# A change to a kernel

A Trainium2 kernel in Tile for eight cores. Each change is traced through the code before it is run; then its result is given, and at the end why.

## The inputs

From the reference program:

~~~python
kernel_name = 'mk_adaln_d1_jaxref_r8_cb75fe'
~~~

The reference program's inputs, by name, type and shape, before any split over the cores:

~~~text
L0_attn_hidden_states: bfloat16 [16, 256, 128]
L0_attn_in_proj_w: bfloat16 [128, 512]
L0_attn_conv_w: bfloat16 [256, 4]
L0_attn_conv_b: bfloat16 [256]
L0_attn_x_proj_w: bfloat16 [256, 96]
L0_attn_dt_proj_w: bfloat16 [64, 256]
L0_attn_dt_proj_b: bfloat16 [256]
L0_attn_dt_ln_w: bfloat16 [64]
L0_attn_b_ln_w: bfloat16 [16]
L0_attn_c_ln_w: bfloat16 [16]
L0_attn_A_log: bfloat16 [256, 16]
L0_attn_D_skip: bfloat16 [256]
L0_attn_out_proj_w: bfloat16 [256, 128]
L0_attn_input_ln_w: bfloat16 [128]
L0_attn_pre_moe_ln_w: bfloat16 [128]
L0_attn_gate_w: bfloat16 [128, 512]
L0_attn_up_w: bfloat16 [128, 512]
L0_attn_down_w: bfloat16 [512, 128]
L0_ffn_w1s: bfloat16 [128, 512]
L0_ffn_w2s: bfloat16 [128, 512]
L0_ffn_w3s: bfloat16 [512, 128]
L0_ffn_W1: bfloat16 [8, 128, 512]
L0_ffn_W2: bfloat16 [8, 128, 512]
L0_ffn_W3: bfloat16 [8, 512, 128]
L0_ffn_Wg: bfloat16 [128, 8]
L0_c: bfloat16 [16, 128]
L0_wmod: bfloat16 [128, 768]
~~~

## The kernel

This version passes the check below. Parts that the changes do not touch are left out, as marked.

~~~python
import concourse.bass as bass
import concourse.tile as tile
from concourse import mybir
F32 = mybir.dt.float32
F32R = mybir.dt.float32r
F16 = mybir.dt.float16
BF16 = mybir.dt.bfloat16
AF = mybir.ActivationFunctionType
ALU = mybir.AluOpType
NB = 2
T = 256
P = 128
NS = 16
BIG = 1.0e36
LEAD = 7
def input_shard_spec():
    ax = ("core_a", "core_b", "hbm")
    return {
        "L0_attn_hidden_states": (ax, None, None),
        "L0_c": (ax, None),
    }
def kernel(tc, ins, outs):
    nc = tc.nc
    with tc.sbuf_pool(name="const", bufs=1) as cp, \
            tc.sbuf_pool(name="work", bufs=2) as wp, \
            tc.sbuf_pool(name="scan", bufs=3) as sp, \
            tc.psum_pool(name="pm", bufs=2) as pm, \
            tc.psum_pool(name="pd", bufs=2) as pd, \
            tc.psum_pool(name="pb", bufs=2) as pb, \
            tc.psum_pool(name="pacc", bufs=2) as pacc:
        body(tc, nc, ins, outs, cp, wp, sp, pm, pd, pb, pacc)
def body(tc, nc, ins, outs, cp, wp, sp, pm, pd, pb, pacc):
    V, S, G, PE, SY = nc.vector, nc.scalar, nc.gpsimd, nc.tensor, nc.sync
    A = lambda n: ins["L0_attn_" + n]
    Fi = lambda n: ins["L0_ffn_" + n]
    out = outs[0]
    LNEXP = "natural_log_exp_and_others"
    def ctile(shape, dt, name):
        return cp.tile(shape, dt, name=name)
    def mm(shape=None, dt=F32):
        return pm.tile(shape or [P, 512], dt, tag="mm", name="mm")
    col = lambda a: a.rearrange("(p o) -> p o", o=1)
    x_tok = ctile([P, NB, 2 * P], BF16, "x_tok")
    win = ctile([P, 512], BF16, "win")
    vecs = ctile([P, 8], BF16, "vecs")
    cT = ctile([P, NB], BF16, "cT")
    wmod = wp.tile([P, 768], BF16, tag="zt", name="wmod", bufs=1)
    cw = ctile([P, 2, 4], BF16, "cw")
    alog = ctile([P, 2, NS], BF16, "alog")
    xpw = ctile([P, 2, 96], BF16, "xpw")
    dtw0 = ctile([64, 256], BF16, "dtw0")
    brow0 = ctile([1, 256], BF16, "brow0")
    wout0 = ctile([P, 2, P], BF16, "wout0")
    wg0 = ctile([P, 512], BF16, "wg0")
    wu0 = ctile([P, 512], BF16, "wu0")
    wd0 = ctile([P, 4, P], BF16, "wd0")
    wgate0 = ctile([P, 8], BF16, "wgate0")
    W1 = ctile([P, 9 * 512], BF16, "W1")
    W2 = ctile([P, 9 * 512], BF16, "W2")
    W3 = ctile([P, 9 * 512], BF16, "W3")
    V.memset(vecs[:], 0.0)
    SY.dma_start(out=x_tok[:], in_=A("hidden_states")[:, :, :].rearrange("b (p j) h -> p b (j h)", j=2))
    S.dma_start(out=cT[:], in_=ins["L0_c"][:, :].rearrange("b d -> d b"))
    S.preload_act_table_set(LNEXP)
    SY.dma_start(out=wmod[:], in_=ins["L0_wmod"][:, :])
    SY.dma_start(out=win[:], in_=A("in_proj_w")[:, :])
    SY.dma_start(out=cw[:], in_=A("conv_w")[:, :].rearrange("(c p) k -> p c k", p=P))
# ... lines 68 to 82 left out
    SY.dma_start(out=wgate0[:], in_=Fi("Wg")[:, :])
    SY.dma_start(out=W3[:, 4096:4608].rearrange("p (c m) -> p c m", c=4), in_=Fi("w3s")[:, :].rearrange("(c p) m -> p c m", p=P))
    SY.dma_start(out=W1[:, 4096:4608], in_=Fi("w1s")[:, :])
    SY.dma_start(out=W2[:, 4096:4608], in_=Fi("w2s")[:, :])
    SY.dma_start(out=W1[:, 0:4096].rearrange("p (e i) -> p e i", e=8), in_=Fi("W1")[:, :, :].rearrange("e h i -> h e i"))
    SY.dma_start(out=W2[:, 0:4096].rearrange("p (e i) -> p e i", e=8), in_=Fi("W2")[:, :, :].rearrange("e h i -> h e i"))
    SY.dma_start(out=W3[:, 0:4096].rearrange("p (e c m) -> p e c m", e=8, c=4),
                 in_=Fi("W3")[:, :, :].rearrange("e (c p) m -> p e c m", p=P))
    def diag(out_ap, in_ap, n):
        G.affine_select(out=out_ap, in_=in_ap, pattern=[[0, n], [-1, P]], compare_op=ALU.is_equal,
                        fill=0.0, base=0, channel_multiplier=1)
    def rsq(src, eps, name):
        l = wp.tile([P, T], F32, tag="rsl", name=name + "l")
        S.activation(out=l[:], in_=src, func=AF.Ln, bias=eps[:])
        r = wp.tile([P, T], F32, tag="rsr", name=name + "r")
        S.activation(out=r[:], in_=l[:], func=AF.Exp, scale=-0.5)
        return r
    recv = ctile([P, NB, 8, T], BF16, "recv")
    send = ctile([P, NB, T], BF16, "send")
# ... lines 102 to 108 left out
    wmod32 = wp.tile([P, 768], F32, tag="PT", name="wmod32", bufs=1)
    identh = ctile([P, P], F16, "identh")
    onesr = ctile([P, T], F32R, "onesr")
    vec32 = ctile([P, 8], F32, "vec32")
# ... lines 113 to 123 left out
    dD = ctile([P, 2, P], F32R, "dD")
    ones16 = ctile([P, P], F16, "ones16")
    sel = ctile([P, NS, P], F16, "sel")
    wout = ctile([P, 2, P], F32R, "wout")
    wg = ctile([P, 512], F32R, "wg")
# ... lines 129 to 131 left out
    identf = ctile([P, P], F32, "identf")
    tri = ctile([P, P], F16, "tri")
    iotaS = ctile([P, 768], F16, "iotaS")
    iota8 = ctile([P, 8], F32, "iota8")
    thr = ctile([P, 3], F32, "thr")
# ... lines 137 to 144 left out
    hns = [ctile([P, T + 4], F32R, "hn%d" % b) for b in range(NB)]
    st = [dict() for _ in range(NB)]
    zeros = ctile([P, T], BF16, "zeros")
    keep = {}
    def warm(n):
        for _ in range(n):
            PE.matmul(keep["o"], lhsT=zeros[:, 0:P], rhs=zeros[:], start=keep["start"], stop=True, skip_group_check=True)
    def setup_first():
        V.memset(zeros[:], 0.0)
        keep.update(o=pacc.tile([P, T], F32, tag="yp", name="keep")[:], start=True)
# ... lines 155 to 162 left out
        for b in range(NB):
            V.memset(hns[b][:, 0:4].bitcast(F32), 0.0)
        V.tensor_scalar(out=cent32[:], in0=identb[:], scalar1=-1.0 / P, scalar2=None, op0=ALU.add)
        V.tensor_copy(out=centb[:], in_=cent32[:])
        G.tensor_copy(out=wmod32[:, 0:256], in_=wmod[:, 0:256])
        G.affine_select(out=sel[:], in_=ones16[:].unsqueeze(1).to_broadcast([P, NS, P]),
                        pattern=[[-1, NS], [0, P]], compare_op=ALU.is_equal, fill=0.0, base=-96,
                        channel_multiplier=1)
    def setup_mod():
        S.activation(out=ec[:], in_=cT[:], func=AF.Exp, scale=-1.0)
        S.activation(out=ec[:], in_=ec[:], func=AF.Ln, bias=1.0)
        S.activation(out=ec[:], in_=ec[:], func=AF.Exp, scale=-1.0)
        V.tensor_tensor(out=sc[:], in0=ec[:], in1=cT[:], op=ALU.mult)
    def mod_part(ks):
        pmod = mm([P, len(ks), NB])
        for i, k in enumerate(ks):
            PE.matmul(pmod[:, i, :], lhsT=wmod32[:, k * P:(k + 1) * P], rhs=sc[:], start=True, stop=True)
        yield
        for i, k in enumerate(ks):
            if k in (1, 4):
                V.tensor_scalar(out=mod[:, k, :], in0=pmod[:, i, :], scalar1=1.0, scalar2=None, op0=ALU.add)
            else:
                V.tensor_copy(out=mod[:, k, :], in_=pmod[:, i, :])
        yield
    def setup_wk():
        V.tensor_copy(out=vec32[:, 0:1], in_=vecs[:, 0:1])
        for h in range(2):
            if h:
                yield
            pw = pd.tile([P, 2, 256], F32, tag="pd", name="pw")
# ... lines 193 to 200 left out
        yield
        V.tensor_scalar(out=Wz[:], in0=win[:, 256:512], scalar1=lnw, scalar2=None, op0=ALU.mult)
    def setup_an():
        S.activation(out=aneg[:], in_=alog[:], func=AF.Exp)
        G.tensor_scalar(out=aneg[:], in0=aneg[:], scalar1=-1.0, scalar2=None, op0=ALU.mult)
        an2 = aneg[:].rearrange("p c n -> p (c n)")
        for i in range(0, 32, 8):
            diag(dA[:, i:i + 8, :], an2[:, i:i + 8].unsqueeze(2).to_broadcast([P, 8, P]), 8)
# ... lines 209 to 225 left out
    def setup_late():
# ... lines 227 to 246 left out
        for b in range(NB):
            gw = wp.tile([P, 8], F32, tag="gw", name="gw")
# ... lines 249 to 260 left out
    def setup_pool():
        G.affine_select(out=identf[:], in_=onesf[:], pattern=[[-1, P]], compare_op=ALU.is_equal, fill=0.0,
                        base=0, channel_multiplier=1)
        G.affine_select(out=tri[:], in_=ones16[:], pattern=[[1, P]], compare_op=ALU.is_gt, fill=0.0,
                        base=0, channel_multiplier=-1)
        G.iota(iotaS[:], pattern=[[1, 768]], base=0, channel_multiplier=0, allow_small_or_imprecise_dtypes=True)
        G.iota(iota8[:], pattern=[[1, 8]], base=0, channel_multiplier=0, allow_small_or_imprecise_dtypes=True)
        G.iota(thr[:], pattern=[[64, 3]], base=64, channel_multiplier=0, allow_small_or_imprecise_dtypes=True)
        G.iota(ce[:], pattern=[[-64, 8]], base=448, channel_multiplier=0, allow_small_or_imprecise_dtypes=True)
    def pre_a(b):
        d = st[b]
        pt = mm([P, T])
        for j in range(2):
            PE.matmul(pt[:, j::2], lhsT=x_tok[:, b, j * P:(j + 1) * P], rhs=identb[:], start=True, stop=True)
        xT = ctile([P, T], BF16, "xT%d" % b)
        S.copy(out=xT[:], in_=pt[:])
        yield
        pxc = pb.tile([P, T], F32, tag="pb", name="pxc")
        PE.matmul(pxc[:], lhsT=centb[:], rhs=xT[:], start=True, stop=True)
        sq = wp.tile([P, T], F32R, tag="sq", name="sq")
        S.activation(out=sq[:], in_=pxc[:], func=AF.Square)
        yield
        pv = mm([P, T])
        PE.matmul(pv[:], lhsT=meanr[:], rhs=sq[:], start=True, stop=True)
        r = rsq(pv[:], epsln, "ln1")
        yield
        h0 = wp.tile([P, T], F32, tag="h0", name="h0")
        V.scalar_tensor_tensor(out=h0[:], in0=pxc[:], scalar=mod[:, 1, b:b + 1], in1=r[:], op0=ALU.mult, op1=ALU.mult)
        sq2 = wp.tile([P, T], F32R, tag="sq", name="sq2")
        S.activation(out=sq2[:], in_=h0[:], func=AF.Square, bias=mod[:, 0, b:b + 1])
        d["h0"] = h0
        yield
        pv2 = mm([P, T])
        PE.matmul(pv2[:], lhsT=meanr[:], rhs=sq2[:], start=True, stop=True)
        r2 = rsq(pv2[:], epsr, "rms1")
# ... lines 296 to 300 left out
    def make_hT(b):
        d = st[b]
        d["hT"] = ctile([P, T], F32, "hT%d" % b)
        G.tensor_scalar(out=d["hT"][:], in0=d["h0"][:], scalar1=mod[:, 0, b:b + 1], scalar2=None, op0=ALU.add)
    def in_proj(b):
        d = st[b]
        pxs = mm([P, 2, T]) if b else pd.tile([P, 2, T], F32, tag="pd", name="pxs")
        for c in range(2):
            for k in range(4):
                PE.matmul(pxs[:, c, :], lhsT=Wk[:, k, c * P:(c + 1) * P], rhs=d["hn"][:, k + 1:k + 1 + T],
                          start=(k == 0), stop=(k == 3))
        d["pxs"] = pxs
    def x_silu(b):
        d = st[b]
        xs = ctile([P, 2, T], F32R, "xs%d" % b)
        for c in range(2):
            S.activation(out=xs[:, c, :], in_=d["pxs"][:, c, :], func=AF.Silu, bias=vec32[:, 5 + c:6 + c])
        d["xs"] = xs
    def z_proj(b):
        pz = mm([P, 2, T]) if b else pd.tile([P, 2, T], F32, tag="pd", name="pz")
        for c in range(2):
            PE.matmul(pz[:, c, :], lhsT=Wz[:, c * P:(c + 1) * P], rhs=st[b]["hn"][:, 4:T + 4], start=True, stop=True)
        st[b]["pz"] = pz
    def z_silu(b):
        zs = ctile([P, 2, T], F32, "zs%d" % b)
        S.activation(out=zs[:], in_=st[b]["pz"][:], func=AF.Silu)
        st[b]["zs"] = zs
    def sigm(t):
        S.activation(out=t, in_=t, func=AF.Ln, bias=1.0)
        S.activation(out=t, in_=t, func=AF.Exp, scale=-1.0)
    def pre_b1():
        d = st[1]
        in_proj(1)
        xs = ctile([P, 2, T], F32R, "xs1")
        e = wp.tile([P, 2, T], F32, tag="sgg", name="ex")
        for c in range(2):
            S.activation(out=e[:, c, :], in_=d["pxs"][:, c, :], func=AF.Exp, scale=-1.0, bias=ncb[:, c:c + 1])
        yield
        yield
# ... lines 340 to 343 left out
        for c in range(2):
            V.scalar_tensor_tensor(out=xs[:, c, :], in0=d["pxs"][:, c, :], scalar=vec32[:, 5 + c:6 + c], in1=e[:, c, :],
                                   op0=ALU.add, op1=ALU.mult)
        d["xs"] = xs
        yield
        x_proj(1)
        yield
        yield
    def pre_z1():
        d = st[1]
        z_proj(1)
        e = wp.tile([P, 2, T], F32, tag="sgg", name="ez")
        S.activation(out=e[:], in_=d["pz"][:], func=AF.Exp, scale=-1.0)
        yield
        yield
# ... lines 359 to 366 left out
    def x_proj(b):
        d = st[b]
        pp = pacc.tile([P, T], F32, tag="yp", name="pp")
        for c in range(2):
            PE.matmul(pp[:], lhsT=xw[:, c, :], rhs=d["xs"][:, c, :], start=(c == 0), stop=(c == 1))
        sq3 = wp.tile([P, T], F32R, tag="sq", name="sq3")
        S.activation(out=sq3[:], in_=pp[:], func=AF.Square)
        d.update(pp=pp, sq3=sq3)
    def pre_c(b):
        d = st[b]
        pv3 = mm([P, T])
        PE.matmul(pv3[:], lhsT=blk[:], rhs=d["sq3"][:], start=True, stop=True)
        r3 = rsq(pv3[:], epsr, "rms2")
# ... lines 380 to 383 left out
        pn = wp.tile([P, T], F32R, tag="pn", name="pn", bufs=1)
        V.scalar_tensor_tensor(out=pn[:], in0=d["pp"][:], scalar=catw, in1=r3[:], op0=ALU.mult, op1=ALU.mult)
        pnh = ctile([P, T], F16, "pnh%d" % b)
        V.tensor_copy(out=pnh[:], in_=pn[:])
        d["pnh"] = pnh
        dt = ctile([P, 2, T], F32R, "dt%d" % b)
        uT = ctile([P, 2, 2, P], F16, "uT%d" % b)
        d.update(dt=dt, uT=uT, dB={}, a={}, Cb={}, pn=pn)
        yield
    def pre_dt(b, cs):
        d = st[b]
        while "pn" not in d:
            yield
            yield
        pn, pnh, dt, uT = d["pn"], d["pnh"], d["dt"], d["uT"]
        for c in cs:
            pdt = mm([P, T])
            PE.matmul(pdt[:], lhsT=dtw[:, c * P:(c + 1) * P], rhs=pn[:], start=True, stop=False)
            PE.matmul(pdt[:], lhsT=brow[:, c * P:(c + 1) * P], rhs=onesr[:], start=False, stop=True)
            if c == 0:
                pbt = pm.tile([P, 2, P], F16, tag="mm", name="pbt")
                for j in range(2):
                    PE.transpose(pbt[:, j, :], pnh[:, j * P:(j + 1) * P], identh[:])
            sgd = wp.tile([P, T], F32, tag="sgd", name="sgd")
            S.activation(out=sgd[:], in_=pdt[:], func=AF.Abs)
            S.activation(out=sgd[:], in_=sgd[:], func=AF.Exp, scale=-1.0)
            S.activation(out=sgd[:], in_=sgd[:], func=AF.Ln, bias=1.0)
            yield
            if c == 0:
                BT = wp.tile([P, 2, NS], F16, tag="BT", name="BT")
# ... lines 414 to 417 left out
            u = wp.tile([P, T], F16, tag="u", name="u")
            V.scalar_tensor_tensor(out=dt[:, c, :], in0=pdt[:], scalar=0.0, in1=sgd[:], op0=ALU.max, op1=ALU.add)
            V.tensor_tensor(out=u[:], in0=dt[:, c, :], in1=d["xs"][:, c, :], op=ALU.mult)
            V.memset(dt[:, c, 0:1].bitcast(F32), BIG)
            yield
            put = pm.tile([P, 2, P], F16, tag="mm", name="put")
            for j in range(2):
                PE.transpose(put[:, j, :], u[:, j * P:(j + 1) * P], identh[:])
            S.copy(out=uT[:, :, c, :], in_=put[:])
            d["ready"] = c
            yield
            yield
    def build_dB(b, i):
        d = st[b]
        q, j = divmod(i, 2)
        t = sp.tile([P, 4, P], F16, tag="dB", bufs=14, name="dB")
        col = d["BT"][:, j, q * 4:(q + 1) * 4].unsqueeze(2).to_broadcast([P, 4, P])
        diag(t[:], col, 4)
        d["dB"][q, j] = t
    def front(b, u):
        d = st[b]
        c, q = divmod(u, 8)
        pa = pd.tile([P, 2, T], F32, tag="pd", name="pa")
        for i in range(2):
            PE.matmul(pa[:, i, :], lhsT=dA[:, c * NS + q * 2 + i, :], rhs=d["dt"][:, c, :], start=True, stop=True)
        a = sp.tile([P, 2 * T], F32, tag="a", bufs=LEAD + 2, name="a")
        S.activation(out=a[:], in_=pa[:].rearrange("p n t -> p (n t)"), func=AF.Exp)
        d["a"][u] = a
        if c == 0:
            pc = pd.tile([P, 2, T], F32, tag="pd", name="pc")
            for i in range(2):
                PE.matmul(pc[:, i, :], lhsT=sel[:, q * 2 + i, :], rhs=d["pnh"][:], start=True, stop=True)
            Cb = sp.tile([P, 2, T], F16, tag="Cb", bufs=10, name="Cb")
            S.copy(out=Cb[:], in_=pc[:])
            d["Cb"][q] = Cb
    def drive(b, u):
        d = st[b]
        c, q = divmod(u, 8)
        pbb = pb.tile([P, 2, T], F32, tag="pb", name="pbb")
        for j in range(2):
            PE.matmul(pbb[:, :, j * P:(j + 1) * P], lhsT=d["uT"][:, j, c, :],
                      rhs=d["dB"][q // 2, j][:, (q % 2) * 2:(q % 2) * 2 + 2, :], start=True, stop=True)
        d["pbb", u] = pbb
    def scan(b, u):
        d = st[b]
        q = u % 8
        hs = sp.tile([P, 2 * T], F16, tag="hs", bufs=4, name="hs")
        V.tensor_tensor_scan(out=hs[:], data0=d["a"][u][:], data1=d["pbb", u][:].rearrange("p n t -> p (n t)"), initial=0.0,
                             op0=ALU.mult, op1=ALU.add)
        hc = sp.tile([P, 2, T], F16, tag="hc", bufs=4, name="hc")
        eng = V if (u == 15 and b == 1) or (b == 0 and u % 4 == 3) else G
        eng.tensor_tensor(out=hc[:], in0=hs[:].rearrange("p (n t) -> p n t", n=2), in1=d["Cb"][q][:], op=ALU.mult)
        d["hc", u] = hc
    def collect(b, u):
        d = st[b]
        c, q = divmod(u, 8)
        if u == 0:
            d["yp"] = pacc.tile([P, 2, T], F32, tag="yp", name="yp")
            d["y2"] = ctile([P, 2, T], F32R, "y2%d" % b)
        yp, hc = d["yp"], d["hc", u]
        if q == 0:
            PE.matmul(yp[:, c, :], lhsT=dD[:, c, :], rhs=d["xs"][:, c, :], start=True, stop=False, skip_group_check=True)
        for i in range(2):
            PE.matmul(yp[:, c, :], lhsT=identh[:], rhs=hc[:, i, :], start=False, stop=(q == 7 and i == 1), skip_group_check=True)
    def gate(b, c):
        d = st[b]
        V.tensor_tensor(out=d["y2"][:, c, :], in0=d["yp"][:, c, :], in1=d["zs"][:, c, :], op=ALU.mult)
    def ff(b):
        d = st[b]
        fh = d["yp"][:, 0, :]
        ft = d["yp"][:, 1, :].rearrange("p (j h) -> p j h", j=2)
        d["fh"] = fh
        def acc(o, l, r, start=False, stop=False):
            PE.matmul(o, lhsT=l, rhs=r, start=start, stop=stop, skip_group_check=True)
        fpool, ftag = (pb, "pb") if b else (pm, "mm")
        def bank(shape):
            return fpool.tile(shape, F32, tag=ftag, name="fbank")
        def hot(n):
            if b:
                warm(n)
        acc(fh, identf[:], d["hT"][:])
        yield
        y2 = d["y2"]
        for c in range(2):
            acc(fh, wout[:, c, :], y2[:, c, :])
        sq = wp.tile([P, T], F32R, tag="sq", name="sq")
        S.activation(out=sq[:], in_=fh, func=AF.Square)
        hot(3)
        yield
        yield
        pv = bank([P, T])
        PE.matmul(pv[:], lhsT=meanr[:], rhs=sq[:], start=True, stop=True)
        r = rsq(pv[:], epsr, "rms3")
        hot(8)
        yield
        hn = wp.tile([P, T], F32R, tag="hn2", name="hn2", bufs=1)
        V.tensor_tensor(out=hn[:], in0=fh, in1=r[:], op=ALU.mult)
        act = wp.tile([P, 4, T], F32R, tag="act", name="act", bufs=1)
        yield
        def ffn(w):
            res = []
            for q in range(2):
                pg = bank([P, 2, T])
                for i in range(2):
                    k = q * 2 + i
                    PE.matmul(pg[:, i, :], lhsT=w[:, k * P:(k + 1) * P], rhs=hn[:], start=True, stop=True)
                res.append(pg)
            return res
        S.preload_act_table_set("silu_and_others")
        pgs = ffn(wg)
        sgs = []
        for q in range(2):
            sgg = wp.tile([P, 2, T], F32, tag="sgg", name="sgg")
            S.activation(out=sgg[:], in_=pgs[q][:], func=AF.Silu)
            sgs.append(sgg)
        S.preload_act_table_set("gelu_and_others" if b else LNEXP)
        hot(4)
        yield
        yield
        pus = ffn(wu)
        hot(3)
        yield
        for q in range(2):
            V.tensor_tensor(out=act[:, q * 2:q * 2 + 2, :], in0=pus[q][:], in1=sgs[q][:], op=ALU.mult)
        yield
        for k in range(4):
            acc(fh, wd[:, k, :], act[:, k, :])
        hot(3)
        yield
        x1 = wp.tile([P, T], F32, tag="x1", name="x1", bufs=1)
        V.scalar_tensor_tensor(out=x1[:], in0=fh, scalar=mod[:, 2, b:b + 1], in1=d["xT"][:], op0=ALU.mult, op1=ALU.add)
        yield
        pl = bank([P, 2, 8])
        for j in range(2):
            acc(ft[:, j, :], x1[:, j::2], identf[:], start=(j == 0))
        for j in range(2):
            PE.matmul(pl[:, j, :], lhsT=x1[:, j::2], rhs=wgp[b][:], start=True, stop=True)
        hot(6)
        yield
        bs = wp.tile([P, 2, 6], F32, tag="bs", name="bs")
        ba = wp.tile([P, 2, 2], F32, tag="ba", name="ba")
        for j in range(2):
            V.bn_stats(out=bs[:, j, :], in_=ft[:, j, :])
        for j in range(2):
            V.bn_aggr(out=ba[:, j, :], in_=bs[:, j, :])
        ve = wp.tile([P, 2], F32, tag="ve", name="ve")
        V.tensor_scalar(out=ve[:], in0=ba[:, :, 1], scalar1=1e-5, scalar2=None, op0=ALU.add)
        r2 = wp.tile([P, 2], F32, tag="r2", name="r2")
        G.tensor_tensor(out=r2[:], in0=ve[:], in1=mhalf[:], op=ALU.pow)
        yield
        yield
        lg = wp.tile([P, 2, 8], F32, tag="lg", name="lg")
        mx = wp.tile([P, 2, 8], F32, tag="mx", name="mx")
        ix = wp.tile([P, 2, 8], mybir.dt.uint32, tag="ix", name="ix")
        xh = wp.tile([P, 2, P], F16, tag="xh", name="xh")
# ... lines 573 to 577 left out
        ixf = wp.tile([P, 2, 1], F32, tag="ixf", name="ixf")
        V.tensor_copy(out=ixf[:], in_=ix[:, :, 0:1])
        V.tensor_scalar(out=xh[:, 0, :], in0=ft[:, 0, :], scalar1=ba[:, 0, 0:1], scalar2=r2[:, 0:1],
                        op0=ALU.subtract, op1=ALU.mult)
        oh = wp.tile([P, 2, 8], F16, tag="oh", name="oh")
        V.tensor_tensor(out=oh[:], in0=iota8[:].unsqueeze(1).to_broadcast([P, 2, 8]), in1=ixf[:].to_broadcast([P, 2, 8]),
                        op=ALU.is_equal)
        V.tensor_scalar(out=xh[:, 1, :], in0=ft[:, 1, :], scalar1=ba[:, 1, 0:1], scalar2=r2[:, 1:2],
                        op0=ALU.subtract, op1=ALU.mult)
        d.update(xh=xh, acc=acc, ft=ft)
        yield
        pr = bank([P, 3, 8])
# ... lines 590 to 595 left out
        gtt = wp.tile([P, 8, 3], F32, tag="gtt", name="gtt")
        V.tensor_tensor(out=gtt[:], in0=pr[:, 2, :].unsqueeze(2).to_broadcast([P, 8, 3]),
                        in1=thr[:].unsqueeze(1).to_broadcast([P, 8, 3]), op=ALU.is_gt)
        t1 = wp.tile([P, 2, 8], F32, tag="t1", name="t1")
        V.tensor_tensor(out=t1[:], in0=pr[:, 0:2, :], in1=oh[:], op=ALU.mult)
        nbk = wp.tile([P, 8, 1], F32, tag="nbk", name="nbk")
        V.tensor_reduce(out=nbk[:], in_=gtt[:], axis=mybir.AxisListType.X, op=ALU.add)
        nb2 = nbk[:].rearrange("p e o -> p (e o)")
        rk = wp.tile([P, 2, 1], F32, tag="rk", name="rk")
        V.tensor_reduce(out=rk[:], in_=t1[:], axis=mybir.AxisListType.X, op=ALU.add)
        inc = wp.tile([P, 8], F32, tag="inc", name="inc")
        V.tensor_tensor_scan(out=inc[:], data0=ones8[:], data1=nb2, initial=0.0, op0=ALU.mult, op1=ALU.add)
        if b == 0:
            yield
            yield
        dl = wp.tile([P, 8], F32, tag="dl", name="dl")
        V.tensor_tensor(out=dl[:], in0=inc[:], in1=nb2, op=ALU.subtract)
        t3 = wp.tile([P, 2, 1], F32, tag="t3", name="t3")
        V.scalar_tensor_tensor(out=t3[:], in0=ixf[:], scalar=64.0, in1=rk[:], op0=ALU.mult, op1=ALU.add)
        V.scalar_tensor_tensor(out=dl[:], in0=dl[:], scalar=64.0, in1=ce[:], op0=ALU.mult, op1=ALU.add)
        le = wp.tile([P, 3, 8], F32, tag="le", name="le")
        V.tensor_tensor(out=le[:], in0=inc[:].unsqueeze(1).to_broadcast([P, 3, 8]),
                        in1=iota8[:, 0:3].unsqueeze(2).to_broadcast([P, 3, 8]), op=ALU.is_le)
        t2 = wp.tile([P, 2, 8], F32, tag="t2", name="t2")
        V.tensor_tensor(out=t2[:], in0=oh[:], in1=dl[:].unsqueeze(1).to_broadcast([P, 2, 8]), op=ALU.mult)
        ef = wp.tile([P, 3], F32, tag="ef", name="ef")
        V.tensor_reduce(out=ef[:].unsqueeze(2), in_=le[:], axis=mybir.AxisListType.X, op=ALU.add)
        dd = wp.tile([P, 2, 1], F32, tag="dd", name="dd")
        V.tensor_reduce(out=dd[:], in_=t2[:], axis=mybir.AxisListType.X, op=ALU.add)
        ei = wp.tile([P, 3], mybir.dt.int32, tag="ei", name="ei")
        V.tensor_scalar(out=ei[:], in0=ef[:], scalar1=7.0, scalar2=None, op0=ALU.min)
        if b == 0:
            yield
            yield
        V.scalar_tensor_tensor(out=dd[:], in0=rk[:], scalar=64.0, in1=dd[:], op0=ALU.is_ge, op1=ALU.mult)
        pos = wp.tile([P, 2, 1], F32, tag="pos", name="pos")
        V.tensor_tensor(out=pos[:], in0=t3[:], in1=dd[:], op=ALU.add)
        Pm = wp.tile([P, 2, 768], F16, tag="Pm", name="Pm")
        for j in range(2):
            V.tensor_scalar(out=Pm[:, j, :], in0=iotaS[:], scalar1=pos[:, j, :], scalar2=None, op0=ALU.is_equal)
        d.update(Pm=Pm, ei=ei)
        yield
    def moe_shared(b):
        d = st[b]
        acc, ft, xh = d["acc"], d["ft"], d["xh"]
        g2, sb, gb = mod[:, 4, b:b + 1], mod[:, 3, b:b + 1], mod[:, 5, b:b + 1]
        pxt = mm([P, T])
        for j in range(2):
            PE.matmul(pxt[:, j * P:(j + 1) * P], lhsT=xh[:, j, :], rhs=identh[:], start=True, stop=True)
        h2 = wp.tile([P, T], F16, tag="h2", name="h2", bufs=1)
        S.activation(out=h2[:], in_=pxt[:], func=AF.Identity, scale=g2, bias=sb)
        yield
        yield
        gs = wp.tile([P, 4, T], BF16, tag="gs", name="gs", bufs=1)
        for q in range(2):
            p1 = pd.tile([P, 2, T], F32, tag="pd", name="p1")
            for i in range(2):
                k = 4096 + (q * 2 + i) * P
                PE.matmul(p1[:, i, :], lhsT=W1[:, k:k + P], rhs=h2[:], start=True, stop=True)
            ge = wp.tile([P, 2, T], F16, tag="ge", name="ge")
            S.activation(out=ge[:], in_=p1[:], func=AF.Gelu)
            p2 = pd.tile([P, 2, T], F32, tag="pd", name="p2")
            for i in range(2):
                k = 4096 + (q * 2 + i) * P
                PE.matmul(p2[:, i, :], lhsT=W2[:, k:k + P], rhs=h2[:], start=True, stop=True)
            yield
            V.tensor_tensor(out=gs[:, q * 2:q * 2 + 2, :], in0=p2[:], in1=ge[:], op=ALU.mult)
            yield
        pzs = mm([P, T])
        for k in range(4):
            PE.matmul(pzs[:], lhsT=W3[:, 4096 + k * P:4096 + (k + 1) * P], rhs=gs[:, k, :], start=(k == 0), stop=(k == 3))
        zsT = wp.tile([P, T], F16, tag="zsT", name="zsT", bufs=1)
        S.activation(out=zsT[:], in_=pzs[:], func=AF.Copy, scale=gb)
        yield
        yield
        for j in range(2):
            acc(ft[:, j, :], zsT[:, j * P:(j + 1) * P], identh[:])
        yield
        yield
    def moe_permute(b):
        d = st[b]
        xh, Pm = d["xh"], d["Pm"]
        g2, sb = mod[:, 4, b:b + 1], mod[:, 3, b:b + 1]
        _, d["eid"] = nc.values_load_multi_w_load_instructions(
            d["ei"][0:1, :], engines=[mybir.EngineType.PE], min_val=0, max_val=7,
            skip_runtime_bounds_check_because="the count of experts is clamped to 7 when it is written")
        xs = wp.tile([P, 704], F16, tag="xsl", name="xsl", bufs=1)
        for lo, hi in ((512, 704), (0, 512)):
            ps = mm([P, hi - lo])
            for j in range(2):
                PE.matmul(ps[:], lhsT=xh[:, j, :], rhs=Pm[:, j, lo:hi], start=(j == 0), stop=(j == 1))
            S.activation(out=xs[:, lo:hi], in_=ps[:], func=AF.Identity, scale=g2, bias=sb)
        d["xs2"] = xs
        zt = wp.tile([P, 768], F16, tag="zt", name="zt", bufs=1)
        G.memset(zt[:, 704:768], 0.0)
        d["zt"] = zt
        yield
        yield
    def moe_experts(b):
        d = st[b]
        acc, ft, Pm, xs, zt, eid = d["acc"], d["ft"], d["Pm"], d["xs2"], d["zt"], d["eid"]
        gb = mod[:, 5, b:b + 1]
        PT = wp.tile([P, 6, T], F16, tag="PT", name="PT", bufs=1)
        z = wp.tile([P, 6, P], F16, tag="z", name="z", bufs=1)
        zp = {}
        gus = {}
        order = (8, 9, 10, 0, 1, 2, 3, 4, 5, 6, 7)
        def wsl(e, W, k):
            return W[:, e * 512 + k * P:e * 512 + (k + 1) * P] if e < 8 else W[:, bass.ds(eid[e - 8] * 512 + k * P, P)]
        def third(e):
            if e in (8, 0, 4):
                zp["t"] = mm([P, 256])
            o = (e % 4) * 64
            for k in range(4):
                PE.matmul(zp["t"][:, o:o + 64], lhsT=wsl(e, W3, k), rhs=gus[e][:, k, :], start=(k == 0), stop=(k == 3))
            if e in (10, 3, 7):
                lo, n = {10: (512, 192), 3: (0, 256), 7: (256, 256)}[e]
                S.activation(out=zt[:, lo:lo + n], in_=zp["t"][:, 0:n], func=AF.Copy, scale=gb)
        def back1(s0):
            pz = mm([P, 2, P], F16)
            for s in range(2):
                PE.transpose(pz[:, s, :], zt[:, (s0 + s) * P:(s0 + s + 1) * P], identh[:])
            return pz
        def back2(s0, pz):
            V.tensor_copy(out=z[:, s0:s0 + 2, :], in_=pz[:])
        def back3(s0, stop=False):
            for s in range(s0, s0 + 2):
                for j in range(2):
                    acc(ft[:, j, :], PT[:, s, j * P:(j + 1) * P], z[:, s, :], stop=(stop and s == s0 + 1 and j == 1))
        pks, ges = {}, {}
        ppt = None
        pz = None
        def finish(i):
            e = order[i]
            gus[e] = wp.tile([P, 4, 64], F16, tag="gu", name="gu", bufs=4)
            V.tensor_tensor(out=gus[e][:], in0=pks[i][:, 1, :, :], in1=ges[i][:], op=ALU.mult)
        for i, e in enumerate(order):
            xe = xs[:, e * 64:(e + 1) * 64]
            pool, tag = (pb, "pb") if b and i % 4 >= 2 else (pd, "pd")
            pk = pool.tile([P, 2, 4, 64], F32, tag=tag, name="pk")
            for m, W in enumerate((W1, W2)):
                for k in range(4):
                    PE.matmul(pk[:, m, k, :], lhsT=wsl(e, W, k), rhs=xe, start=True, stop=True)
            ge = wp.tile([P, 4, 64], F16, tag="ge2", name="ge2", bufs=3)
            S.activation(out=ge[:], in_=pk[:, 0, :, :], func=AF.Gelu)
            pks[i], ges[i] = pk, ge
            if i >= 2:
                third(order[i - 2])
            if i in (1, 4):
                h = 1 if i == 1 else 0
                ppt = mm([P, 3, T], F16)
                for s in range(3):
                    for j in range(2):
                        PE.transpose(ppt[:, s, j * P:(j + 1) * P], Pm[:, j, (h * 3 + s) * P:(h * 3 + s + 1) * P], identh[:])
            if i == 6:
                pz = back1(4)
# ... lines 752 to 760 left out
            if i in (1, 4):
                h = 1 if i == 1 else 0
                V.tensor_copy(out=PT[:, h * 3:h * 3 + 3, :], in_=ppt[:])
            if i == 6:
# ... lines 765 to 779 left out
        yield
    def chain(*gens):
        for g in gens:
            yield from g
    def take(g, n=1):
        for _ in range(n):
            if next(g, 0) == 0:
                return False
        return True
    with tc.manual_schedule(engines={mybir.EngineType.Activation, mybir.EngineType.PE, mybir.EngineType.DVE, mybir.EngineType.Pool}):
        setup_first()
        p0, p1, wk, late = pre_a(0), pre_a(1), setup_wk(), setup_late()
        take(p0)
        take(p1)
        warm(1)
        take(p0)
        take(p1)
        setup_mod()
        warm(1)
        take(p0)
        warm(2)
        for _ in mod_part((0, 1)):
            pass
        take(p1)
        setup_an()
        take(p0)
        take(p1)
        take(wk)
        warm(2)
        take(p0)
        take(wk)
        take(p1)
        S.preload_act_table_set("silu_and_others")
        warm(3)
        take(p0)
        in_proj(0)
        take(wk)
        take(p1)
        G.tensor_copy(out=wmod32[:, 256:768], in_=wmod[:, 256:768])
        make_hT(0)
        make_hT(1)
# ... lines 821 to 828 left out
        take(late)
        c0 = chain(pre_c(0), pre_dt(0, (0,)))
        take(c0)
        take(late)
# ... lines 833 to 843 left out
        front(0, 1)
        nf, nb = 2, 0
        first = chain(pre_b1(), pre_c(1), pre_dt(1, (0,)))
        others = chain(pre_dt(0, (1,)), pre_z1(), pre_dt(1, (1,)), late)
        ff0 = ff(0)
        m0 = None
        def can_front():
            return nf < min(32, g + LEAD + 1) and st[nf // 16].get("ready", -1) >= nf % 16 // 8
        def fill():
            nonlocal m0
            if g < 16:
                if g >= 1:
                    take(first)
                take(others)
                return
            if g == 16:
                for _ in first:
                    pass
                for _ in others:
                    pass
                return
            if not take(ff0) and nf == 32:
                if m0 is None:
                    S.preload_act_table_set("gelu_and_others")
                    m0 = chain(moe_permute(0), moe_shared(0), moe_experts(0))
                take(m0)
        for g in range(32):
            if g + 1 < 32:
                drive(*divmod(g + 1, 16))
            early = nf - g < 4
            if early and can_front():
                front(*divmod(nf, 16))
                nf += 1
            if not early:
                fill()
                if can_front():
                    front(*divmod(nf, 16))
                    nf += 1
            if g >= 2 and g != 17:
                collect(*divmod(g - 2, 16))
            if g == 16:
                collect(0, 15)
            if g in (11, 27):
                if g == 27:
                    f1 = ff(1)
                take(f1 if g == 27 else ff0)
            if early:
                fill()
# ... lines 892 to 894 left out
            if g == 16:
                gate(0, 1)
            while "BT" in st[1] and nb < min(8, (g - 8) * 2):
                build_dB(1, nb)
                nb += 1
            fill()
            if nf % 16 >= 8 and can_front():
                front(*divmod(nf, 16))
                nf += 1
        collect(1, 14)
        collect(1, 15)
        gate(1, 1)
        keep.update(o=st[0]["fh"], start=False)
        for _ in ff0:
            pass
        S.preload_act_table_set(LNEXP)
        if m0 is None:
            m0 = chain(moe_permute(0), moe_shared(0), moe_experts(0))
        take(f1, 6)
        s1 = None
        while take(f1):
            take(m0, 2)
            if s1 is None and "xh" in st[1]:
                s1 = moe_shared(1)
        for _ in m0:
            pass
        take(s1, 3)
        for _ in moe_permute(1):
            pass
        take(s1)
        e1 = moe_experts(1)
        take(e1, 2)
        take(s1)
        take(e1, 2)
        take(s1)
        take(e1, 2)
        take(s1)
        take(e1, 2)
        for _ in s1:
            pass
        for _ in e1:
            pass
    with tc.collective(replica_groups=[list(range(8))], shared_outs=[recv[:]], sems=2) as cc:
        for b in range(NB):
# ... lines 939 to 943 left out
~~~

## The check

Each version is built for the chip and then run in the instruction-level simulator with its race detector on. The run must end, and the outputs must be finite and agree with the reference within bounds. A version can fail by a data race, a semaphore race, a deadlock, NaN or inf, wrong values, a read of memory that it has not written, or a refusal by the build. The simulator fills memory that was never written with NaN and refuses most reads of bytes that still belong to an earlier tile. Tile gives a tile its slot at its first write; tiles of one tag take their slots in the order in which the code first writes them, while other ready work may be reordered; a deadlock over slots is found when the kernel is built.

## Change 1, to the kernel above

~~~diff
--- before.py
+++ after.py
@@ -502,13 +502,13 @@
             acc(fh, wout[:, c, :], y2[:, c, :])
         sq = wp.tile([P, T], F32R, tag="sq", name="sq")
         S.activation(out=sq[:], in_=fh, func=AF.Square)
-        hot(3)
+        hot(2)
         yield
         yield
         pv = bank([P, T])
         PE.matmul(pv[:], lhsT=meanr[:], rhs=sq[:], start=True, stop=True)
         r = rsq(pv[:], epsr, "rms3")
-        hot(8)
+        hot(5)
         yield
         hn = wp.tile([P, T], F32R, tag="hn2", name="hn2", bufs=1)
         V.tensor_tensor(out=hn[:], in0=fh, in1=r[:], op=ALU.mult)
@@ -531,18 +531,16 @@
             S.activation(out=sgg[:], in_=pgs[q][:], func=AF.Silu)
             sgs.append(sgg)
         S.preload_act_table_set("gelu_and_others" if b else LNEXP)
-        hot(4)
+        hot(2)
         yield
         yield
         pus = ffn(wu)
-        hot(3)
         yield
         for q in range(2):
             V.tensor_tensor(out=act[:, q * 2:q * 2 + 2, :], in0=pus[q][:], in1=sgs[q][:], op=ALU.mult)
         yield
         for k in range(4):
             acc(fh, wd[:, k, :], act[:, k, :])
-        hot(3)
         yield
         x1 = wp.tile([P, T], F32, tag="x1", name="x1", bufs=1)
         V.scalar_tensor_tensor(out=x1[:], in0=fh, scalar=mod[:, 2, b:b + 1], in1=d["xT"][:], op0=ALU.mult, op1=ALU.add)
@@ -552,7 +550,6 @@
             acc(ft[:, j, :], x1[:, j::2], identf[:], start=(j == 0))
         for j in range(2):
             PE.matmul(pl[:, j, :], lhsT=x1[:, j::2], rhs=wgp[b][:], start=True, stop=True)
-        hot(6)
         yield
         bs = wp.tile([P, 2, 6], F32, tag="bs", name="bs")
         ba = wp.tile([P, 2, 2], F32, tag="ba", name="ba")
@@ -605,9 +602,7 @@
         V.tensor_reduce(out=rk[:], in_=t1[:], axis=mybir.AxisListType.X, op=ALU.add)
         inc = wp.tile([P, 8], F32, tag="inc", name="inc")
         V.tensor_tensor_scan(out=inc[:], data0=ones8[:], data1=nb2, initial=0.0, op0=ALU.mult, op1=ALU.add)
-        if b == 0:
-            yield
-            yield
+        yield
         dl = wp.tile([P, 8], F32, tag="dl", name="dl")
         V.tensor_tensor(out=dl[:], in0=inc[:], in1=nb2, op=ALU.subtract)
         t3 = wp.tile([P, 2, 1], F32, tag="t3", name="t3")
@@ -624,9 +619,7 @@
         V.tensor_reduce(out=dd[:], in_=t2[:], axis=mybir.AxisListType.X, op=ALU.add)
         ei = wp.tile([P, 3], mybir.dt.int32, tag="ei", name="ei")
         V.tensor_scalar(out=ei[:], in0=ef[:], scalar1=7.0, scalar2=None, op0=ALU.min)
-        if b == 0:
-            yield
-            yield
+        yield
         V.scalar_tensor_tensor(out=dd[:], in0=rk[:], scalar=64.0, in1=dd[:], op0=ALU.is_ge, op1=ALU.mult)
         pos = wp.tile([P, 2, 1], F32, tag="pos", name="pos")
         V.tensor_tensor(out=pos[:], in0=t3[:], in1=dd[:], op=ALU.add)
@@ -639,7 +632,10 @@
         d = st[b]
         acc, ft, xh = d["acc"], d["ft"], d["xh"]
         g2, sb, gb = mod[:, 4, b:b + 1], mod[:, 3, b:b + 1], mod[:, 5, b:b + 1]
-        pxt = mm([P, T])
+        spool, stag = (pb, "pb") if b else (pd, "pd")
+        def sbank(shape):
+            return spool.tile(shape, F32, tag=stag, name="sbank")
+        pxt = sbank([P, T])
         for j in range(2):
             PE.matmul(pxt[:, j * P:(j + 1) * P], lhsT=xh[:, j, :], rhs=identh[:], start=True, stop=True)
         h2 = wp.tile([P, T], F16, tag="h2", name="h2", bufs=1)
@@ -648,20 +644,20 @@
         yield
         gs = wp.tile([P, 4, T], BF16, tag="gs", name="gs", bufs=1)
         for q in range(2):
-            p1 = pd.tile([P, 2, T], F32, tag="pd", name="p1")
+            p1 = sbank([P, 2, T])
             for i in range(2):
                 k = 4096 + (q * 2 + i) * P
                 PE.matmul(p1[:, i, :], lhsT=W1[:, k:k + P], rhs=h2[:], start=True, stop=True)
             ge = wp.tile([P, 2, T], F16, tag="ge", name="ge")
             S.activation(out=ge[:], in_=p1[:], func=AF.Gelu)
-            p2 = pd.tile([P, 2, T], F32, tag="pd", name="p2")
+            p2 = sbank([P, 2, T])
             for i in range(2):
                 k = 4096 + (q * 2 + i) * P
                 PE.matmul(p2[:, i, :], lhsT=W2[:, k:k + P], rhs=h2[:], start=True, stop=True)
             yield
             V.tensor_tensor(out=gs[:, q * 2:q * 2 + 2, :], in0=p2[:], in1=ge[:], op=ALU.mult)
             yield
-        pzs = mm([P, T])
+        pzs = sbank([P, T])
         for k in range(4):
             PE.matmul(pzs[:], lhsT=W3[:, 4096 + k * P:4096 + (k + 1) * P], rhs=gs[:, k, :], start=(k == 0), stop=(k == 3))
         zsT = wp.tile([P, T], F16, tag="zsT", name="zsT", bufs=1)
@@ -674,6 +670,9 @@
         yield
     def moe_permute(b):
         d = st[b]
+        while "Pm" not in d:
+            yield
+            yield
         xh, Pm = d["xh"], d["Pm"]
         g2, sb = mod[:, 4, b:b + 1], mod[:, 3, b:b + 1]
         _, d["eid"] = nc.values_load_multi_w_load_instructions(
@@ -697,20 +696,20 @@
         gb = mod[:, 5, b:b + 1]
         PT = wp.tile([P, 6, T], F16, tag="PT", name="PT", bufs=1)
         z = wp.tile([P, 6, P], F16, tag="z", name="z", bufs=1)
-        zp = {}
         gus = {}
         order = (8, 9, 10, 0, 1, 2, 3, 4, 5, 6, 7)
         def wsl(e, W, k):
             return W[:, e * 512 + k * P:e * 512 + (k + 1) * P] if e < 8 else W[:, bass.ds(eid[e - 8] * 512 + k * P, P)]
         def third(e):
-            if e in (8, 0, 4):
-                zp["t"] = mm([P, 256])
+            if "zp" not in keep:
+                keep["zp"] = mm([P, 2, 256])
+            zp = keep["zp"][:, b, :]
             o = (e % 4) * 64
             for k in range(4):
-                PE.matmul(zp["t"][:, o:o + 64], lhsT=wsl(e, W3, k), rhs=gus[e][:, k, :], start=(k == 0), stop=(k == 3))
+                PE.matmul(zp[:, o:o + 64], lhsT=wsl(e, W3, k), rhs=gus[e][:, k, :], start=(k == 0), stop=(k == 3))
             if e in (10, 3, 7):
                 lo, n = {10: (512, 192), 3: (0, 256), 7: (256, 256)}[e]
-                S.activation(out=zt[:, lo:lo + n], in_=zp["t"][:, 0:n], func=AF.Copy, scale=gb)
+                S.activation(out=zt[:, lo:lo + n], in_=zp[:, 0:n], func=AF.Copy, scale=gb)
         def back1(s0):
             pz = mm([P, 2, P], F16)
             for s in range(2):
@@ -862,10 +861,11 @@
                 for _ in others:
                     pass
                 return
-            if not take(ff0) and nf == 32:
+            take(ff0)
+            if nf == 32 and "xh" in st[0]:
                 if m0 is None:
                     S.preload_act_table_set("gelu_and_others")
-                    m0 = chain(moe_permute(0), moe_shared(0), moe_experts(0))
+                    m0 = chain(moe_shared(0), moe_permute(0), moe_experts(0))
                 take(m0)
         for g in range(32):
             if g + 1 < 32:
@@ -909,19 +909,22 @@
             pass
         S.preload_act_table_set(LNEXP)
         if m0 is None:
-            m0 = chain(moe_permute(0), moe_shared(0), moe_experts(0))
+            m0 = chain(moe_shared(0), moe_permute(0), moe_experts(0))
         take(f1, 6)
-        s1 = None
+        while "xh" not in st[1]:
+            take(f1)
+            take(m0)
+        s1 = moe_shared(1)
+        take(s1, 2)
+        take(f1)
+        take(s1)
         while take(f1):
-            take(m0, 2)
-            if s1 is None and "xh" in st[1]:
-                s1 = moe_shared(1)
+            pass
+        take(s1, 2)
+        p1 = moe_permute(1)
+        take(p1)
         for _ in m0:
             pass
-        take(s1, 3)
-        for _ in moe_permute(1):
-            pass
-        take(s1)
         e1 = moe_experts(1)
         take(e1, 2)
         take(s1)
~~~

### Trace

1. The hunks, in order.
 - `hot(...)` counts in `ff` shrink or vanish: fewer PE warming matmuls onto `keep["o"]`.
 - Two `if b == 0: yield yield` pairs become one `yield` each, for both b.
 - `moe_shared`: `pxt`, `p1`, `p2`, `pzs` move to `sbank`: pool `pd` for b=0, `pb` for b=1, two banks each.
 - `moe_permute` gains a wait for `"Pm"`.
 - `third`: three `mm([P, 256])` tiles per b become one kept tile `mm([P, 2, 256])`, shared by both b.
 - `fill`: `m0` starts once `"xh" in st[0]` and `nf == 32`; shared now precedes permute.
 - Tail: `moe_shared(1)` starts earlier, and `moe_permute(1)` is taken before `m0` is drained.

2. Warming. `warm` multiplies `zeros` with `start=keep["start"]`, which is False after `keep.update(o=st[0]["fh"], start=False)`. Each removed call added zero and no consumer waits on it. `hot` acts only for b=1. Closed.

3. Yields of `ff`, as printed: 1 after the identity; 2, 3 after `sq`; 4 after `rsq`; 5 after `act`; 6, 7 after silu; 8, 9, 10, 11, 12; 13, 14 after `r2`; 15 after `d.update(xh=xh, acc=acc, ft=ft)`; 16 after `inc`; 17 after `ei`; 18 after `Pm`. `xh`, `acc` and `ft` exist at yield 15, so `moe_shared` finds its names. The last read of `ft` in `ff` is the second `xh` half, traced before yield 15, so the shared `acc(ft...)` comes after it. The order is recorded.

4. Can `moe_permute(0)` meet a missing `Pm`? Its new loop yields until `"Pm" in d`. `fill` calls `take(ff0)` before `take(m0)`, so `ff0` advances, and `for _ in ff0` finishes it after the loop. No endless Python loop.

5. Kept tile: 2 × 256 × 4 = 2048 bytes, exactly one bank. For e = 8, 9, 10 the offsets are 0, 64, 128; for 0..3 and 4..7 they are 0..192. Each group of four matmuls is issued consecutively, starting with `start=(k == 0)`. The Trainium skill's PSUM page says the flag clears bits over the bank and leaves data; no group is open across another `third`, so finished values survive. The read of `zp[:, 0:n]` precedes the next overwrite in tracing, and same-bank accesses of two engines within a tensor are serialized. Values close.

6. Does that tile starve `mm`? The tag has two slots, and one is held from the first `third` for b=0 to the last ACT read for b=1. The rest share one slot: `ppt` is read by its DVE copy in the same iteration and `pz` is read by `back2`; `ps` is read by its own ACT. `ff(0)` also uses `mm`, but permute's wait for `Pm` puts all its banks before the kept tile. `ff(1)` uses `pb`. A single slot therefore suffices for the printed users, with one consequence: a second `ps` must wait for the ACT that reads the first.

7. `moe_shared(0)` in `pd`: `nf == 32` means all fronts are issued, so `pa` users are past. `p1` is freed by Gelu and `p2` by the DVE product; `pzs` follows. For b=1 in `pb`: `pxt` is read by ACT, `pr` by DVE, and `p1` and `p2` as for b=0. No cycle in the printed order. The interplay of `pzs` with expert `pk` tiles in `pb` depends on where `finish` is called, which is left out.

8. Activation tables: gelu is loaded when `m0` starts, LNEXP before `take(f1, 6)`, and `ff(1)` reloads gelu after its silu (yield 6) before `m0` is taken again. `f1`'s single take at g=27 has no ACT. Closed.

9. Single-buffer tags in the tail. `p1 = moe_permute(1)` / `take(p1)`: `f1` is exhausted, so `Pm` is there and this take runs the whole body: both `ps` tiles, both `S.activation(out=xs[:, lo:hi], ...)` and `G.memset(zt[:, 704:768], 0.0)`. `xs` has `tag="xsl", bufs=1`; `zt` has `bufs=1`. Only afterwards comes `for _ in m0: pass`. Are reads of the b=0 `xs` still to be issued then?

10. Count the takes of `m0`. `fill` is called twice per g, and at g=16 it returns early. `ff0` has one take at g=11; yield 15 needs 14 fills, the last at g=23. `can_front` needs `nf < g + 8`, so nf can become 32 only at g=24, after that trip's first `fill` when not early. At most `m0` is taken once at g=24 and twice in g=25..31: 15.

11. In the tail `f1` stands at yield 1 + 6 = 7. The loop `while "xh" not in st[1]` runs for yields 8..15: 8 takes of `m0`. Nothing more until `take(p1)`: 23 at most. `moe_shared` uses 10 (2 + 4 + 2 + 2) and `moe_permute` 2, leaving at most 11 for `moe_experts`.

12. `moe_experts` has 11 trips, and its inner yields lie in left-out lines. The printed body traces `ppt` on PE under `if i in (1, 4)` and, after the gap, its DVE copy under a second `if i in (1, 4)`, the shape of a trip cut by a yield as in `moe_shared`. With two yields per trip, 11 takes stop near i=5, and `xe` for i=6..10 is not issued. With one yield per trip, 11 takes just cover i=10, and any later start of `m0` leaves trips over. This count cannot be fixed from the printed lines.

13. If one `xe` matmul remains: the ACT write of `xs` for b=1 needs the slot of `xs` for b=0, released only after that matmul on PE. PE holds in program order first ps, second ps, then the remaining `xe`. The second `ps` needs the one free `mm` slot, held by the first `ps` until that same ACT write reads it. ACT waits for PE and PE for ACT. Even without the `ps` step, later `pk` tiles need Gelus queued behind the blocked ACT write, since `manual_schedule` includes ACT and PE.

14. `zt` alone would not close a cycle: the Pool memset waits for the b=0 transposes, and the printed expert code issues nothing on Pool. The previous order, draining `m0` before `moe_permute(1)`, kept both tags apart.

15. Ranking: the value and PSUM changes close. The open fault is the early `take(p1)` against `xsl` with one buffer; it becomes a build-time slot deadlock unless every expert matmul of b=0 that reads `xs` was already issued, which holds only at the most favourable count. Forecast: deadlock, with a real remainder for a one-yield trip.

Verdict before the run: it deadlocks (chance of passing: 35 in 100).

### Result

The version deadlocked.

~~~text
concourse.bass_interp.DeadlockException: Deadlock detected!
Tile zt_1544 (needed by I-1545, InstMemset from kernel.py::689) is waiting for a slot of tag 'zt' (without tag= or offset=, a tile's tag is its name) of pool 'work' (bufs=1); all of that tag's slots are held by zt_1256.
Tile mm_1540 (needed by I-1541, InstMatmult from kernel.py::685) is waiting for a slot of tag 'mm' (without tag= or offset=, a tile's tag is its name) of pool 'pm' (bufs=2); all of that tag's slots are held by mm_1366, mm_1536.
Tile xsl_1535 (needed by I-1539, InstActivation from kernel.py::686) is waiting for a slot of tag 'xsl' (without tag= or offset=, a tile's tag is its name) of pool 'work' (bufs=1); all of that tag's slots are held by xsl_1247.
If the tiles on a line above must be live at the same time, raise bufs= for their tag or give some of them another tag.
Core 0, ins I-1542, InstMatmult from kernel.py::685 deadlocked waiting for instruction I-1541, InstMatmult from kernel.py::685 to start in instruction I-1542
Core 0, ins I-1543, InstActivation from kernel.py::686 deadlocked waiting for instruction I-1542, InstMatmult from kernel.py::685 to complete in instruction I-1543
Core 0, ins I-1543, InstActivation from kernel.py::686 deadlocked waiting for instruction I-1539, InstActivation from kernel.py::686 to start in instruction I-1543
Core 0, ins I-1549, InstMatmult from kernel.py::737 deadlocked waiting for instruction I-1542, InstMatmult from kernel.py::685 to start in instruction I-1549
Core 0, ins I-1550, InstMatmult from kernel.py::737 deadlocked waiting for instruction I-1549, InstMatmult from kernel.py::737 to start in instruction I-1550
Core 0, ins I-1551, InstMatmult from kernel.py::737 deadlocked waiting for instruction I-1549, InstMatmult from kernel.py::737 to start in instruction I-1551
Core 0, ins I-1552, InstMatmult from kernel.py::737 deadlocked waiting for instruction I-1549, InstMatmult from /opt
~~~

## Trying a fix

Step 13 found this. `xsl_1535`, wanted by I-1539, waits for `xsl_1247`; `mm_1540` waits for `mm_1536`, the first `ps`, which blocks I-1542. The b=0 expert matmul I-1549 queues behind I-1542. Every `m0` matmul must therefore be traced before `take(p1)`.

~~~diff
--- before.py
+++ after.py
@@ -922,8 +922,8 @@
             pass
         take(s1, 2)
+        for _ in m0:
+            pass
         p1 = moe_permute(1)
         take(p1)
-        for _ in m0:
-            pass
         e1 = moe_experts(1)
         take(e1, 2)
~~~

All reads of the b=0 `xs` and `zt` now precede the b=1 writes on every engine, so both single slots come free, and the first `ps` can be read before the second needs its slot. The kept `zp` tile still leaves one `mm` slot, and `pzs` shares `pb` with expert `pk` tiles; their readers appear to depend only on earlier work. The left-out expert lines keep a smaller risk of a hidden second fault. Chance of passing: 86 in 100.

The patched version passed the check.

The run confirms that the reordered tail builds and computes right; the patched version was not run on a chip. The patch cures the fault for the check and gives up one part of the change, the overlap of `moe_permute(1)` with the rest of `m0`. "Every `m0` matmul must" is too strong: the `xsl` slot needs only the matmuls that read batch 0's `xs` through `xe` to come first.

## Why change 1 failed

The rule, from the message and from `manual_schedule` keeping each listed engine's order, is that no reader that still holds a slot may be ordered, directly or through other waits, behind the write that waits for that slot. Before the change `for _ in m0: pass` stood in front of `moe_permute(1)`, so batch 0's readers of `xs` and `zt` were all traced before batch 1's writes, and one slot per tag was enough.

On a chip. The build stops while the instructions are being ordered, so no program exists and nothing reaches a chip.

The trace in hindsight. Steps 9 and 13 decided it. Step 14 stands on the printed lines: batch 0's experts issue nothing on Pool there, so none of their work queues behind the memset. `zt` most likely appears in the message because batch 0's transposes of it are held up on PE by the `xsl` cycle; no run shows `zt` alone. The count of 23 takes, 11 for `moe_experts`, recounts as an upper bound. Step 12 rested on left-out yields; the result settles that expert trips remained. Step 6's conclusion holds: with the kept `zp` tile unchanged, the two `mm` slots sufficed in the patched version.

To carry over. When a change starts the next batch's stage before the previous batch's generator is drained, check each tag that stage writes whose slots may all still be held, for readers that the kept order of an engine puts, directly or through other waits, behind the waiting write. A tag with `bufs=1` is only the plainest case.
